# Start-up reordering of the first groups across PE, ACT and DVE, with PE warm-up matmuls and an earlier first transpose of the quantised activations

A Trainium2 kernel in raw Bass, reviewed for correctness before it was run.

## The reference

~~~python
import numpy as np
import jax
import jax.numpy as jnp
def _softmax(x, axis=-1):
    return jax.nn.softmax(x, axis=axis)
def _gelu(x):
    return jax.nn.gelu(x, approximate=True)
def _silu(x):
    return jax.nn.silu(x)
def _sigmoid(x):
    return jax.nn.sigmoid(x)
def _layernorm(x, axis=-1, eps=1e-05):
    m = jnp.mean(x, axis=axis, keepdims=True)
    v = jnp.var(x, axis=axis, keepdims=True)
    return (x - m) / jnp.sqrt(v + eps)
def _scatter_add(tgt, idx, src, axis=0):
    return tgt.at[idx].add(src)
def _segment_sum(src, seg, n):
    return jax.ops.segment_sum(src, seg, n)
kernel_name = 'mk_adaln_d1_jaxref_r8_967b26'
def setup_inputs(seed: int=0):
    np.random.seed(seed)
    _w = jnp.asarray
    def _L0_attn_setup():
        import jax, jax.numpy as jnp
        import numpy as np
        B, T, C = (2, 256, 128)
        NHEADS = 16
        HEAD_DIM = C // NHEADS
        THETA = 10000.0
        SCALE_BASE = 512.0
        GN_EPS = 1e-05
        def _rotate_half(x):
            x1 = x[..., 0::2]
            x2 = x[..., 1::2]
            return jnp.stack([-x2, x1], axis=-1).reshape(x.shape)
        def _rope_xpos(q, k, T):
            d = q.shape[-1]
            half = jnp.arange(0, d, 2, dtype=jnp.float32)
            inv_freq = 1.0 / THETA ** (half / d)
            t = jnp.arange(T, dtype=jnp.float32)
            freqs = t[:, None] * inv_freq[None, :]
            freqs = jnp.repeat(freqs, 2, axis=-1)
            scale_vec = (half + 0.4 * d) / (1.4 * d)
            power = (t - T // 2) / SCALE_BASE
            scale = scale_vec[None, :] ** power[:, None]
            scale = jnp.repeat(scale, 2, axis=-1)
            cos, sin = (jnp.cos(freqs), jnp.sin(freqs))
            q = q * (cos * scale) + _rotate_half(q) * (sin * scale)
            k = k * (cos / scale) + _rotate_half(k) * (sin / scale)
            return (q, k)
        def _decay_mask(T):
            gamma = 1.0 - 2.0 ** (-5.0 - jnp.arange(NHEADS, dtype=jnp.float32))
            idx = jnp.arange(T)
            diff = idx[:, None] - idx[None, :]
            causal = diff >= 0
            expn = jnp.where(causal, diff, 0).astype(jnp.float32)
            return jnp.where(causal[None], gamma[:, None, None] ** expn[None], 0.0)
        key = jax.random.key(seed)
        ks = jax.random.split(key, 4)
        s = 0.02
        return {'x': jax.random.normal(ks[0], (B, T, C), jnp.float32), 'w_qkv': jax.random.normal(ks[1], (3 * C, C), jnp.float32) * s, 'w_gated': jax.random.normal(ks[2], (C, C), jnp.float32) * s, 'w_proj': jax.random.normal(ks[3], (C, C), jnp.float32) * s, 'gn_weight': jnp.ones((C,), jnp.float32), 'gn_bias': jnp.zeros((C,), jnp.float32)}
    _L0_attn_in = _L0_attn_setup()
    def _L0_ffn_setup():
        import jax, jax.numpy as jnp
        import numpy as np
        B, S, IN, OUT = (4, 1024, 128, 128)
        EPS = 1e-06
        def _xla_quantized_matmul(x2d, weight_q, weight_scale):
            amax = jnp.max(jnp.abs(x2d), axis=-1, keepdims=True)
            x_scale = jnp.maximum(amax, EPS) / 127.0
            x_q = jnp.clip(jnp.round(x2d / x_scale), -128, 127).astype(jnp.int8)
            acc = jax.lax.dot_general(x_q, weight_q, (((1,), (1,)), ((), ())), preferred_element_type=jnp.int32)
            return acc.astype(jnp.float32) * x_scale * weight_scale[None, :]
        key = jax.random.key(seed)
        k1, k2, k3, k4 = jax.random.split(key, 4)
        x = jax.random.normal(k1, (B, S, IN), dtype=jnp.float32)
        weight_q = jax.random.randint(k2, (OUT, IN), -128, 128, dtype=jnp.int32).astype(jnp.int8)
        weight_scale = jax.random.uniform(k3, (OUT,), dtype=jnp.float32, minval=0.001, maxval=0.01)
        bias = jax.random.normal(k4, (OUT,), dtype=jnp.float32) * 0.01
        return {'x': x, 'weight_q': weight_q, 'weight_scale': weight_scale, 'bias': bias}
    _L0_ffn_in = _L0_ffn_setup()
    _L0_c = _w((lambda *s: np.random.randn(*s).astype(np.float32) * 0.05)(1, 128))
    _L0_wmod = _w((lambda *s: np.random.randn(*s).astype(np.float32) * 0.05)(128, 6 * 128) * 128 ** (-0.5))
    _d = {'L0_attn_x': _L0_attn_in['x'], 'L0_attn_w_qkv': _L0_attn_in['w_qkv'], 'L0_attn_w_gated': _L0_attn_in['w_gated'], 'L0_attn_w_proj': _L0_attn_in['w_proj'], 'L0_attn_gn_weight': _L0_attn_in['gn_weight'], 'L0_attn_gn_bias': _L0_attn_in['gn_bias'], 'L0_ffn_weight_q': _L0_ffn_in['weight_q'], 'L0_ffn_weight_scale': _L0_ffn_in['weight_scale'], 'L0_ffn_bias': _L0_ffn_in['bias'], 'L0_c': _L0_c, 'L0_wmod': _L0_wmod}
    _x0 = _d['L0_attn_x']
    _d['L0_attn_x'] = jax.random.normal(jax.random.fold_in(jax.random.key(seed), 1), (1, 2048, 128), dtype=_x0.dtype)
    del _x0
    return _d
def reference(L0_attn_x, L0_attn_w_qkv, L0_attn_w_gated, L0_attn_w_proj, L0_attn_gn_weight, L0_attn_gn_bias, L0_ffn_weight_q, L0_ffn_weight_scale, L0_ffn_bias, L0_c, L0_wmod):
    def _L0_attn_ref(x, w_qkv, w_gated, w_proj, gn_weight, gn_bias):
        import jax, jax.numpy as jnp
        import numpy as np
        B, T, C = (2, 256, 128)
        NHEADS = 16
        HEAD_DIM = C // NHEADS
        THETA = 10000.0
        SCALE_BASE = 512.0
        GN_EPS = 1e-05
        def _rotate_half(x):
            x1 = x[..., 0::2]
            x2 = x[..., 1::2]
            return jnp.stack([-x2, x1], axis=-1).reshape(x.shape)
        def _rope_xpos(q, k, T):
            d = q.shape[-1]
            half = jnp.arange(0, d, 2, dtype=jnp.float32)
            inv_freq = 1.0 / THETA ** (half / d)
            t = jnp.arange(T, dtype=jnp.float32)
            freqs = t[:, None] * inv_freq[None, :]
            freqs = jnp.repeat(freqs, 2, axis=-1)
            scale_vec = (half + 0.4 * d) / (1.4 * d)
            power = (t - T // 2) / SCALE_BASE
            scale = scale_vec[None, :] ** power[:, None]
            scale = jnp.repeat(scale, 2, axis=-1)
            cos, sin = (jnp.cos(freqs), jnp.sin(freqs))
            q = q * (cos * scale) + _rotate_half(q) * (sin * scale)
            k = k * (cos / scale) + _rotate_half(k) * (sin / scale)
            return (q, k)
        def _decay_mask(T):
            gamma = 1.0 - 2.0 ** (-5.0 - jnp.arange(NHEADS, dtype=jnp.float32))
            idx = jnp.arange(T)
            diff = idx[:, None] - idx[None, :]
            causal = diff >= 0
            expn = jnp.where(causal, diff, 0).astype(jnp.float32)
            return jnp.where(causal[None], gamma[:, None, None] ** expn[None], 0.0)
        Bx, Tx, Cx = x.shape
        qkv = x @ w_qkv.T
        q, k, v = jnp.split(qkv, 3, axis=-1)
        def to_heads(u):
            return u.reshape(Bx, Tx, NHEADS, HEAD_DIM).transpose(0, 2, 1, 3)
        q, k, v = (to_heads(q), to_heads(k), to_heads(v))
        q, k = _rope_xpos(q, k, Tx)
        mask = _decay_mask(Tx)
        scores = jnp.einsum('bhtd,bhsd->bhts', q, k) * HEAD_DIM ** (-0.5)
        scores = scores * mask[None]
        y = jnp.einsum('bhts,bhsd->bhtd', scores, v)
        y = y.transpose(0, 2, 1, 3).reshape(Bx, Tx, Cx)
        yt = y.transpose(0, 2, 1).reshape(Bx, NHEADS, HEAD_DIM, Tx)
        mean = yt.mean(axis=(2, 3), keepdims=True)
        var = yt.var(axis=(2, 3), keepdims=True)
        yn = (yt - mean) / jnp.sqrt(var + GN_EPS)
        yn = yn.reshape(Bx, Cx, Tx)
        yn = yn * gn_weight[None, :, None] + gn_bias[None, :, None]
        yn = yn.transpose(0, 2, 1)
        out = jax.nn.silu(x @ w_gated.T) * yn
        return out @ w_proj.T
    def _L0_ffn_ref(x, weight_q, weight_scale, bias):
        import jax, jax.numpy as jnp
        import numpy as np
        B, S, IN, OUT = (4, 1024, 128, 128)
        EPS = 1e-06
        def _xla_quantized_matmul(x2d, weight_q, weight_scale):
            amax = jnp.max(jnp.abs(x2d), axis=-1, keepdims=True)
            x_scale = jnp.maximum(amax, EPS) / 127.0
            x_q = jnp.clip(jnp.round(x2d / x_scale), -128, 127).astype(jnp.int8)
            acc = jax.lax.dot_general(x_q, weight_q, (((1,), (1,)), ((), ())), preferred_element_type=jnp.int32)
            return acc.astype(jnp.float32) * x_scale * weight_scale[None, :]
        orig_shape = x.shape
        x2d = x.reshape(-1, orig_shape[-1])
        out = _xla_quantized_matmul(x2d, weight_q, weight_scale)
        out = out.reshape(*orig_shape[:-1], out.shape[-1])
        out = out + bias
        return out
    x = L0_attn_x
    mod = (_silu(L0_c) @ L0_wmod).reshape(L0_c.shape[0], 6, 1, -1)
    sa, ca, ga, sb, cb, gb = (mod[:, 0], mod[:, 1], mod[:, 2], mod[:, 3], mod[:, 4], mod[:, 5])
    ga = (2 * (ga >= 0) - 1) * jnp.maximum(jnp.abs(ga), 0.25)
    gb = (2 * (gb >= 0) - 1) * jnp.maximum(jnp.abs(gb), 0.25)
    h = _layernorm(x, axis=-1) * (1 + ca) + sa
    x = x + ga * _L0_attn_ref(h, L0_attn_w_qkv, L0_attn_w_gated, L0_attn_w_proj, L0_attn_gn_weight, L0_attn_gn_bias)
    h = _layernorm(x, axis=-1) * (1 + cb) + sb
    x = x + gb * _L0_ffn_ref(h, L0_ffn_weight_q, L0_ffn_weight_scale, L0_ffn_bias)
    return x
_drawn_inputs = setup_inputs
def setup_inputs(seed=0):
    import zlib
    import numpy as np
    out = dict(_drawn_inputs(seed))
    spreads = {'L0_attn_gn_weight': (1.0, 0.6), 'L0_attn_gn_bias': (0.0, 0.8)}
    factors = {'L0_attn_w_qkv': 6.682,
     'L0_attn_w_gated': 6.633,
     'L0_attn_w_proj': 6.669,
     'L0_ffn_bias': 38.667}
    for name, (base, spread) in spreads.items():
        noise = np.random.default_rng([zlib.crc32(name.encode()), seed]).standard_normal(out[name].shape)
        drawn = base * np.exp(spread * noise) if base else spread * noise
        out[name] = jnp.asarray(drawn.astype(out[name].dtype))
    for name, factor in factors.items():
        out[name] = (out[name] * factor).astype(out[name].dtype)
    return out
~~~

## The kernel before

This version passed the check below.

Parts that the change does not touch are left out, as marked.

~~~python
from contextlib import ExitStack
import numpy as np
import concourse.bass as bass
from concourse import mybir
F32 = mybir.dt.float32
BF16 = mybir.dt.bfloat16
I32 = mybir.dt.int32
ALU = mybir.AluOpType
ACT = mybir.ActivationFunctionType
AX = mybir.AxisListType
P = 128
T = 2048
C = 128
H, D = 16, 8
L = 32
NJ = P // L
NG = H // NJ
TILES = T // P
GT = 2
GROUPS = TILES // GT
GW = GT * P
NC = GW // L
SLOTS = NC + 1
LN_EPS = 1e-5
Q_EPS = 1e-6
Q_MAX = 127.0
ROUND = 12582912.0
WIDTHS = dict(ident=P, ropec=TILES * 2 * D, ropes=TILES * 2 * D, mask=P, qdec=L, vdec=H, jmask=NJ, kmask=L,
              decay=SLOTS, heads=P)
AT, _n = {}, 0
for _k, _w in WIDTHS.items():
    AT[_k] = (_n, _n + _w)
    _n += _w
CONSTS = _n
def constants():
    gamma = 1.0 - 2.0 ** (-5.0 - np.arange(H))
    half = np.arange(0, D, 2, dtype=np.float32)
    inv_freq = (np.float32(1.0) / np.float32(10000.0) ** (half / np.float32(D))).astype(np.float32)
    t = np.arange(T, dtype=np.float32)
    angle = (t[:, None] * inv_freq[None, :]).astype(np.float32).astype(np.float64)
    scale = ((half + 0.4 * D) / (1.4 * D))[None, :].astype(np.float64) ** ((t - T // 2) / 512.0)[:, None]
    cos, sin = np.cos(angle), np.sin(angle)
    def table(first, second):
        return np.concatenate([first, second], axis=1)
    ropec = np.stack([table(cos * scale, cos * scale), table(cos / scale, cos / scale)], axis=1)
    ropes = np.stack([table(-sin * scale, sin * scale), table(-sin / scale, sin / scale)], axis=1)
    by_tile = lambda a: a.reshape(TILES, P, 2 * D).transpose(1, 0, 2).reshape(P, TILES * 2 * D)
    p = np.arange(P)
    pos = np.arange(L)
    head_of = p // D
    j, s = p // L, p % L
    head = NJ * np.arange(NG)[None, :] + j[:, None]
    mask = (pos[None, None, :] >= s[:, None, None]) * gamma[head][:, :, None] ** (-float(L)) * D ** -0.5
    c = {
        "ident": np.eye(P),
        "ropec": by_tile(ropec),
        "ropes": by_tile(ropes),
        "mask": mask.reshape(P, P),
        "qdec": gamma[head_of][:, None] ** pos[None, :],
        "vdec": gamma[None, :] ** (L - p % L)[:, None],
        "jmask": (head_of % NJ)[:, None] == np.arange(NJ)[None, :],
        "kmask": ((head_of % NJ)[:, None] == (pos // D)[None, :]) * D ** -0.5,
        "decay": np.where(np.arange(SLOTS)[None, :] == 0, 0.0, gamma[head_of][:, None] ** float(L)),
        "heads": (head_of[:, None] == head_of[None, :]) / float(D),
    }
    return np.concatenate([np.asarray(c[k], np.float32) for k in WIDTHS], axis=1)
def build(nc, x, wqkv, wgate, wproj, gnw, gnb, wq8, wscale, fbias, cvec, wmod, consts, out):
    with ExitStack() as ctx:
        def sb(name, shape, dt=F32):
            return ctx.enter_context(nc.sbuf_tensor(name, shape, dt))
        def sem(name):
            return ctx.enter_context(nc.semaphore(name))
        X = sb("X", [P, TILES, C])
        K = sb("K", [P, CONSTS])
        Wqkv = sb("Wqkv", [C, 3 * C])
        Wg = sb("Wg", [C, C])
        Wp = sb("Wp", [C, C])
        Wmod = sb("Wmod", [C, 6 * C])
        Gn = sb("Gn", [C, 2])
        Cc = sb("Cc", [C, 1])
        W8 = sb("W8", [C, C], I32)
        Frow = sb("Frow", [P, 2, C])
        const = {k: K[:, a:b] for k, (a, b) in AT.items()}
        expo = sb("expo", [P, GT])
        silu_c = sb("silu_c", [C, 1])
        silu_b = sb("silu_b", [C, P])
        mcol = sb("mcol", [C, 2])
        mrow = sb("mrow", [P, 4, C])
        gate_abs = sb("gate_abs", [P, 2, C])
        gate_sgn = sb("gate_sgn", [P, 2, C])
        gate_big = sb("gate_big", [P, 2, C])
        gate = sb("gate", [P, 2, C])
        cb1 = sb("cb1", [P, C])
        WpG = sb("WpG", [C, C])
        gscale = sb("gscale", [P, C])
        gbias = sb("gbias", [P, C])
        wf0 = sb("wf0", [C, C])
        wf = sb("wf", [C, C])
        wf1 = sb("wf1", [C, C])
        wf2 = sb("wf2", [C, C])
        wpart = sb("wpart", [C, 3, C], BF16)
        st1 = sb("st1", [P, TILES, 6])
        mv1 = sb("mv1", [P, TILES, 2])
        ve1 = sb("ve1", [P, TILES])
        rs1 = sb("rs1", [P, TILES])
        XN = sb("XN", [P, 2, GT, C])
        HT = sb("HT", [C, 2, GW])
        SG = sb("SG", [C, T])
        T1 = sb("T1", [P, 2, 2 * C])
        T2 = sb("T2", [P, 2, 2 * C])
        QK = sb("QK", [P, 2, GT, 2 * C])
        VD = sb("VD", [P, 2, GT, C])
        QG = sb("QG", [C, 2, NG, GW])
        KX = sb("KX", [C, 2, NC, NJ, L])
        VX = sb("VX", [P, 2, NC, NG, L])
        VB = sb("VB", [P, 2, GT, NJ, C])
        AM = sb("AM", [P, 3, NJ * P])
        KV = sb("KV", [C, 2, L, SLOTS])
        SC = sb("SC", [C, 2, L, SLOTS])
        DEC = sb("DEC", [C, L, SLOTS])
        Y = sb("Y", [C, T])
        SGY = sb("SGY", [C, T])
# ... lines 123 to 130 left out
        WA = sb("WA", [C, C])
        WB = sb("WB", [C, C])
# ... lines 133 to 136 left out
        XB = sb("XB", [P, 6, GT, C])
# ... lines 138 to 142 left out
        Z = sb("Z", [P, 2, GT, C])
        ZC = sb("ZC", [P, 2, GT, C])
# ... lines 145 to 148 left out
        U = sb("U", [P, 2, GT, C])
        rbias = sb("rbias", [P, 2])
        XQ = sb("XQ", [C, 2, GW], BF16)
        OUT = sb("OUT", [P, 2, GT, C])
        def bank(name):
            return ctx.enter_context(nc.psum_tensor(name, [P, 512], F32))
        pH = bank("pH")
        pQ = [bank("pQ0"), bank("pQ1")]
        pR = bank("pR")
        pK = bank("pK")
        pA = [bank("pA0"), bank("pA1")]
        pY = bank("pY")
        pP = [pA[0], pA[1], pY, pH]
        pU = [pR, pK]
        pF = [pQ[0], pQ[1]]
        x_loaded = [sem(f"x_loaded{g}") for g in range(GROUPS)]
        consts_loaded = sem("consts_loaded")
        ident_loaded = sem("ident_loaded")
        mod_loaded = sem("mod_loaded")
        mod_rows_loaded = sem("mod_rows_loaded")
        weights_loaded = sem("weights_loaded")
        out_weights_loaded = sem("out_weights_loaded")
        dve_set = sem("dve_set")
        qg_zeroed, vb_zeroed, vx_zeroed = sem("qg_zeroed"), sem("vb_zeroed"), sem("vx_zeroed")
        silu_ready, silu_rows = sem("silu_ready"), sem("silu_rows")
        mod_psum, mcol_ready, mrow_ready = sem("mod_psum"), sem("mcol_ready"), sem("mrow_ready")
        mod_step = sem("mod_step")
        gates_ready = sem("gates_ready")
        ln1_stats, ln1_mv, ln1_ve, ln1_rstd = sem("ln1_stats"), sem("ln1_mv"), sem("ln1_ve"), sem("ln1_rstd")
        xn_ready, ht_psum, ht_ready = sem("xn_ready"), sem("ht_psum"), sem("ht_ready")
        qkv_psum, qkv_read = sem("qkv_psum"), sem("qkv_read")
        g_psum, g_ready = sem("g_psum"), sem("g_ready")
        rope_parts, qk_ready, vd_ready = sem("rope_parts"), sem("qk_ready"), sem("vd_ready")
        qt_psum, kt_psum, kx_ready = sem("qt_psum"), sem("kt_psum"), sem("kx_ready")
        qg_ready = sem("qg_ready")
        vb_loaded = [sem("vb_loaded0"), sem("vb_loaded1")]
        vx_ready = sem("vx_ready")
        kv_psum, kv_ready, states_ready = sem("kv_psum"), sem("kv_ready"), sem("states_ready")
        a_psum, a_ready, y_partial = sem("a_psum"), sem("a_ready"), sem("y_partial")
        y_psum, y_ready, gn_stats = sem("y_psum"), sem("y_ready"), sem("gn_stats")
        gn_step, gn_psum, gn_ve, gn_rstd = sem("gn_step"), sem("gn_psum"), sem("gn_ve"), sem("gn_rstd")
        gate_ready, prep_step, gated_y = sem("gate_ready"), sem("prep_step"), sem("gated_y")
        wa_ready, wb_ready = sem("wa_ready"), sem("wb_ready")
        proj_psum, x2_ready = sem("proj_psum"), sem("x2_ready")
        xb_ready = sem("xb_ready")
        ln2_stats, ln2_mv, ln2_ve, ln2_rstd = sem("ln2_stats"), sem("ln2_mv"), sem("ln2_ve"), sem("ln2_rstd")
        nb2_ready = sem("nb2_ready")
        z_ready, zc_ready, h2_ready = sem("z_ready"), sem("zc_ready"), sem("h2_ready")
        amax_ready, xs_ready, rx_ready = sem("amax_ready"), sem("xs_ready"), sem("rx_ready")
        u_ready, u_psum, xq_ready = sem("u_ready"), sem("u_psum"), sem("xq_ready")
        ffn_psum, out_ready = sem("ffn_psum"), sem("out_ready")
        out_stored = [sem("out_stored0"), sem("out_stored1")]
        x_tiles = x.rearrange("(n p) c -> p n c", p=P)
        out_tiles = out.rearrange("(n p) c -> p n c", p=P)
        block = ctx.enter_context(nc.Block())
        @block.sync
        def _(sp):
            def load_x(g):
                sp.dma_start(X[:, GT * g:GT * g + GT, :], x_tiles[:, GT * g:GT * g + GT, :]).then_inc(x_loaded[g], 16)
            load_x(0)
            sp.dma_start(Cc[:], cvec).then_inc(mod_loaded, 16)
            sp.dma_start(Wmod[:, 0:2 * C], wmod[:, 0:2 * C]).then_inc(mod_loaded, 16)
            sp.dma_start(K[:, 0:P], consts[:, 0:P]).then_inc(ident_loaded, 16)
            sp.dma_start(Wqkv[:], wqkv).then_inc(weights_loaded, 16)
            load_x(1)
            sp.dma_start(K[:, P:CONSTS], consts[:, P:CONSTS]).then_inc(consts_loaded, 16)
            sp.dma_start(Wg[:], wgate).then_inc(weights_loaded, 16)
            load_x(2)
            sp.dma_start(Wmod[:, 2 * C:6 * C], wmod[:, 2 * C:6 * C]).then_inc(mod_rows_loaded, 16)
            for g in range(3, GROUPS):
                load_x(g)
# ... lines 220 to 225 left out
            def spread_v(g):
# ... lines 227 to 230 left out
                for m in range(NJ):
                    rows = slice(L * m, L * m + L)
                    sp.dma_start(VB[rows, b, :, m, :], VD[rows, b, :, :]).then_inc(vb_loaded[b], 16)
            sp.wait_ge(vb_zeroed, 1)
            for g in range(GROUPS):
# ... lines 236 to 242 left out
        def _(pool):
# ... lines 244 to 247 left out
            def ln1_root(g):
                t = slice(GT * g, GT * g + GT)
                pool.wait_ge(ln1_mv, GT * (g + 1))
                pool.tensor_scalar(ve1[:, t], mv1[:, t, 1], LN_EPS, None, ALU.add).then_inc(ln1_ve, 1)
                pool.wait_ge(ln1_ve, g + 1)
                pool.tensor_tensor(rs1[:, t], ve1[:, t], expo[:], ALU.pow).then_inc(ln1_rstd, 1)
            def ln2_root(g):
                t = slice(GT * g, GT * g + GT)
                pool.wait_ge(ln2_ve, g + 1)
                pool.tensor_tensor(rs2[:, t], ve2[:, t], expo[:], ALU.pow).then_inc(ln2_rstd, 1)
# ... lines 258 to 265 left out
            def gate_y(g):
                pool.wait_ge(y_ready, g + 1)
                pool.wait_ge(g_ready, g + 1)
                t = slice(GW * g, GW * g + GW)
                pool.tensor_tensor(SGY[:, t], Y[:, t], SG[:, t], ALU.mult).then_inc(gated_y, 1)
            def gated_weights():
# ... lines 272 to 281 left out
            def split_weights(k):
# ... lines 283 to 285 left out
                if after is None:
                    ins.then_inc(gates_ready, 1)
                else:
                    ins.then_inc(prep_step, 1)
                    pool.wait_ge(prep_step, 4 + 2 * k)
                    pool.tensor_tensor(after[:], rest[:], wpart[:, part, :], ALU.subtract).then_inc(prep_step, 1)
            pool.memset(QG[:, 0], 0.0)
            ln1_root(0)
            ln1_root(1)
            pool.memset(QG[:, 1], 0.0).then_inc(qg_zeroed, 1)
            add_rotations(0)
            ln1_root(2)
# ... lines 298 to 335 left out
        def _(act):
            act.wait_ge(mod_loaded, 32)
            act.activation(silu_c[:], Cc[:], ACT.Silu).then_inc(silu_ready, 1)
            def norm_in(g):
                b = g % 2
                act.wait_ge(mcol_ready, 2)
                act.wait_ge(ht_psum, g + 1)
                if g >= 2:
                    act.wait_ge(g_psum, g - 1)
                act.activation(HT[:, b, :], pH[:, 0:GW], ACT.Identity, bias=mcol[:, 0:1], scale=mcol[:, 1:2])\
                    .then_inc(ht_ready, 1)
            def gate_in(g):
                act.wait_ge(g_psum, g + 1)
                act.activation(SG[:, GW * g:GW * g + GW], pH[:, GW:2 * GW], ACT.Silu).then_inc(g_ready, 1)
            def spread_k(g):
                act.wait_ge(consts_loaded, 16)
                act.wait_ge(kt_psum, g + 1)
                if g >= 2:
                    act.wait_ge(a_psum, GT * (g - 1))
                for j in range(NJ):
                    act.activation(KX[:, g % 2, :, j, :], pK[:, 0:GW].rearrange("p (n t) -> p n t", t=L), ACT.Copy,
                                   scale=const["jmask"][:, j:j + 1])\
                        .then_inc(kx_ready, 1)
            def spread_v(g):
                b = g % 2
                act.wait_ge(vx_zeroed, 1)
                act.wait_ge(vd_ready, GT * (g + 1))
                if g >= 2:
                    act.wait_ge(y_psum, g - 1)
                src = VD[:, b].rearrange("p i (q c) -> p i q c", q=NG)
                for m in range(NJ):
                    for j in range(NJ):
                        act.copy(VX[L * j:L * j + L, b, m::NJ, :, D * j:D * j + D],
                                 src[L * m:L * m + L, :, :, D * j:D * j + D]).then_inc(vx_ready, 1)
            def spread_q(g):
                act.wait_ge(qg_zeroed, 1)
                act.wait_ge(qt_psum, g + 1)
                if g >= 2:
                    act.wait_ge(y_psum, g - 1)
                for q in range(NG):
                    rows = slice(L * q, L * q + L)
                    act.copy(QG[rows, g % 2, q, :], pR[rows, 0:GW]).then_inc(qg_ready, 1)
            norm_in(0)
            gate_in(0)
            norm_in(1)
            spread_q(0)
            spread_k(0)
            gate_in(1)
            act.wait_ge(mod_psum, 2)
            act.copy(mrow[:], pY[:].rearrange("p (a c) -> p a c", a=4)).then_inc(mrow_ready, 1)
            spread_v(0)
            norm_in(2)
            for g in range(GROUPS):
                if g + 1 < GROUPS:
                    spread_v(g + 1)
                    spread_q(g + 1)
                    spread_k(g + 1)
                if g + 2 < GROUPS:
                    gate_in(g + 2)
                if g + 3 < GROUPS:
                    norm_in(g + 3)
            def keep_x2(g):
                act.wait_ge(proj_psum, g + 1)
                if g >= 4:
                    act.wait_ge(xb_ready, g - 3)
                    act.wait_ge(zc_ready, g - 3)
                act.copy(X2[:, g % 4], pP[g % 4][:, 0:GW].rearrange("p (i c) -> p i c", i=GT)).then_inc(x2_ready, 1)
            def normed_x(g):
                act.wait_ge(nb2_ready, g + 1)
                if g >= 2:
                    act.wait_ge(zc_ready, g - 1)
                for i in range(GT):
                    n = GT * g + i
                    act.activation(Z[:, g % 2, i, :], X2[:, g % 4, i, :], ACT.Identity, bias=nb2[:, n:n + 1],
                                   scale=rs2[:, n:n + 1]).then_inc(z_ready, 1)
            def quantize(g):
                b = g % 2
# ... lines 413 to 419 left out
            def unbias(g):
                b = g % 2
                act.wait_ge(u_psum, g + 1)
                if g >= 2:
                    act.wait_ge(ffn_psum, g - 1)
                act.activation(XQ[:, b, :], pU[b][:, 0:GW], ACT.Identity, bias=rbias[:, 1:2]).then_inc(xq_ready, 1)
            act.wait_ge(gates_ready, 2)
            act.wait_ge(gn_rstd, 1)
# ... lines 428 to 446 left out
        def _(dve):
# ... lines 448 to 491 left out
            def decay_y(g):
                dve.wait_ge(y_psum, g + 1)
                dve.tensor_tensor(Y[:, GW * g:GW * g + GW].rearrange("p (n t) -> p n t", t=L),
                                  pY[:, 0:GW].rearrange("p (n t) -> p n t", t=L),
                                  const["qdec"][:, None, :].to_broadcast([C, NC, L]), ALU.mult).then_inc(y_ready, 1)
            def states(g):
# ... lines 498 to 500 left out
                if g == 0:
                    dve.memset(KV[:, 0, :, 0:1], 0.0).then_inc(kv_ready, 1)
                else:
                    dve.wait_ge(states_ready, g)
                    dve.tensor_copy(KV[:, b, :, 0], SC[:, 1 - b, :, NC]).then_inc(kv_ready, 1)
                dve.wait_ge(kv_psum, g + 1)
                dve.tensor_tensor(KV[:, b, :, 1:SLOTS].rearrange("p e n -> p n e"),
                                  pR[:, GW:2 * GW].rearrange("p (n e) -> p n e", e=L),
                                  const["kmask"][:, None, :].to_broadcast([C, NC, L]), ALU.mult).then_inc(kv_ready, 1)
                dve.wait_ge(kv_ready, 2 * (g + 1))
                dve.tensor_tensor_scan(SC[:, b].rearrange("p e n -> p (e n)"), DEC[:].rearrange("p e n -> p (e n)"),
                                       KV[:, b].rearrange("p e n -> p (e n)"), 0.0, ALU.mult, ALU.add)\
                    .then_inc(states_ready, 1)
            def mask_scores(n):
                dve.wait_ge(a_psum, n + 1)
                if n >= 3:
                    dve.wait_ge(y_partial, n - 2)
                dve.tensor_tensor(AM[:, n % 3, :].rearrange("p (m t) -> p m t", m=NJ),
                                  pA[n % 2][:].rearrange("p (m t) -> p m t", m=NJ),
                                  const["mask"][:, None, :].to_broadcast([P, NJ, P]), ALU.mult).then_inc(a_ready, 1)
            def group_stats(g):
                dve.wait_ge(y_ready, g + 1)
                dve.bn_stats(gst[:, g, :], Y[:, GW * g:GW * g + GW]).then_inc(gn_stats, 1)
            def gates():
                dve.wait_ge(mrow_ready, 1)
                raw = mrow[:, ::3, :]
                dve.scalar_tensor_tensor(gate_abs[:], raw, -1.0, raw, ALU.mult, ALU.max).then_inc(mod_step, 1)
                dve.tensor_scalar(gate_sgn[:], raw, 0.0, 2.0, ALU.is_ge, ALU.mult).then_inc(mod_step, 1)
                dve.tensor_scalar(cb1[:], mrow[:, 2, :], 1.0, None, ALU.add).then_inc(mod_step, 1)
                dve.wait_ge(out_weights_loaded, 16 * 6)
                dve.tensor_copy(wf0[:], W8[:]).then_inc(mod_step, 1)
                dve.wait_ge(mod_step, 6)
                dve.tensor_scalar(gate_big[:], gate_abs[:], 0.25, None, ALU.max).then_inc(mod_step, 1)
                dve.wait_ge(mod_step, 7)
                dve.scalar_tensor_tensor(gate[:], gate_sgn[:], -1.0, gate_big[:], ALU.add, ALU.mult)\
                    .then_inc(gate_ready, 1)
            dve.memset(VB[:], 0.0).then_inc(vb_zeroed, 1)
            ln1(0)
            ln1_apply(0)
            dve.wait_ge(mod_psum, 1)
            dve.tensor_copy(mcol[:, 0:1], pA[0][:, 0:1]).then_inc(mcol_ready, 1)
            dve.tensor_scalar(mcol[:, 1:2], pA[0][:, 1:2], 1.0, None, ALU.add).then_inc(mcol_ready, 1)
            ln1(1)
            dve.wait_ge(silu_ready, 1)
            dve.memset(silu_b[:], 1.0).then_inc(mod_step, 1)
            dve.wait_ge(mod_step, 1)
            dve.tensor_scalar(silu_b[:], silu_b[:], silu_c[:], None, ALU.mult).then_inc(silu_rows, 1)
            dve.wait_ge(consts_loaded, 16)
            dve.tensor_copy(DEC[:], const["decay"][:, None, :].to_broadcast([C, L, SLOTS])).then_inc(mod_step, 1)
            ln1_apply(1)
            for i in range(GT):
                rope(0, i)
            ln1(2)
            for i in range(GT):
                rope(1, i)
            ln1_apply(2)
            mask_scores(0)
            mask_scores(1)
            dve.wait_ge(mod_step, 2)
            states(0)
            ln1(3)
            for g in range(GROUPS):
                if g >= 1:
                    mask_scores(GT * g)
                    group_stats(g - 1)
                    mask_scores(GT * g + 1)
                if g + 3 < GROUPS:
                    ln1_apply(g + 3)
                if g + 2 < GROUPS:
                    rope(g + 2, 0)
                if g + 1 < GROUPS:
                    states(g + 1)
                if g + 2 < GROUPS:
                    rope(g + 2, 1)
                if g + 4 < GROUPS:
                    ln1(g + 4)
                if g == 1:
                    gates()
                decay_y(g)
            group_stats(GROUPS - 1)
            dve.wait_ge(gn_stats, GROUPS)
            dve.bn_aggr(gmv[:], gst[:].rearrange("p g s -> p (g s)")).then_inc(gn_step, 1)
            dve.wait_ge(gn_step, 1)
            dve.scalar_tensor_tensor(ge2[:, 1:2], gmv[:, 0:1], gmv[:, 0:1], gmv[:, 1:2], ALU.mult, ALU.add)
            dve.tensor_scalar(ge2[:, 0:1], gmv[:, 0:1], -1.0, None, ALU.mult).then_inc(gn_step, 1)
            dve.wait_ge(gn_psum, 1)
            dve.tensor_copy(ghead[:], pR[:, 0:2]).then_inc(gn_step, 1)
            dve.wait_ge(gn_step, 3)
            dve.tensor_tensor(gsq[:], ghead[:, 0:1], ghead[:, 0:1], ALU.mult).then_inc(gn_step, 1)
# ... lines 590 to 598 left out
            def shift(g):
                t = slice(GT * g, GT * g + GT)
                dve.wait_ge(ln2_rstd, g + 1)
                dve.scalar_tensor_tensor(nb2[:, t], mv2[:, t, 0], -1.0, rs2[:, t], ALU.mult, ALU.mult)\
                    .then_inc(nb2_ready, 1)
            def ln2(g):
# ... lines 605 to 611 left out
                if g >= 1:
                    shift(g - 1)
                t = slice(GT * g, GT * g + GT)
                dve.wait_ge(ln2_mv, GT * (g + 1))
                dve.tensor_scalar(ve2[:, t], mv2[:, t, 1], LN_EPS, None, ALU.add).then_inc(ln2_ve, 1)
# ... lines 617 to 630 left out
            def absmax(g):
                t = slice(GT * g, GT * g + GT)
                dve.wait_ge(h2_ready, g + 1)
                dve.tensor_reduce(am[:, t], H2[:, g % 3], AX.X, ALU.max, apply_absolute_value=True)\
                    .then_inc(amax_ready, 1)
            def scale(g):
                t = slice(GT * g, GT * g + GT)
                dve.wait_ge(amax_ready, g + 1)
                dve.tensor_scalar(xs[:, t], am[:, t], Q_EPS, 1.0 / Q_MAX, ALU.max, ALU.mult).then_inc(xs_ready, 1)
            def inverse(g):
                t = slice(GT * g, GT * g + GT)
                dve.wait_ge(xs_ready, g + 1)
                dve.reciprocal(rx[:, t], xs[:, t]).then_inc(rx_ready, 1)
            for g in range(GROUPS):
                ln2(g)
                if g >= 2:
                    absmax(g - 2)
                    if g >= 4:
                        finish(g - 4, 0)
                    scale(g - 2)
                    if g >= 4:
                        finish(g - 4, 1)
                    inverse(g - 2)
                if g >= 1:
                    modulate(g - 1)
            last = GROUPS - 1
            shift(last)
            absmax(last - 1)
            modulate(last)
            scale(last - 1)
            finish(last - 3, 0)
            inverse(last - 1)
            finish(last - 3, 1)
            absmax(last)
            scale(last)
            inverse(last)
            for g in range(last - 2, GROUPS):
                for i in range(GT):
                    finish(g, i)
        @block.tensor
        def _(pe):
            ident = const["ident"]
            pe.wait_ge(mod_loaded, 32)
            pe.wait_ge(silu_ready, 1)
            pe.matmul(pA[0][:, 0:1], Wmod[:, 0:C], silu_c[:], start=True, stop=True)
            pe.matmul(pA[0][:, 1:2], Wmod[:, C:2 * C], silu_c[:], start=True, stop=True).then_inc(mod_psum, 1)
            def transpose_x(g):
                pe.wait_ge(ident_loaded, 16)
                pe.wait_ge(xn_ready, GT * (g + 1))
                if g >= 1:
                    pe.wait_ge(g_ready, g)
                for i in range(GT):
                    ins = pe.transpose(pH[:, P * i:P * i + P], XN[:, g % 2, i, :], ident)
                ins.then_inc(ht_psum, 1)
            def project_qkv(g, i):
                n = GT * g + i
                pe.wait_ge(weights_loaded, 32)
                pe.wait_ge(ht_ready, g + 1)
                if n >= 2:
                    pe.wait_ge(vd_ready, n - 1)
                pe.matmul(pQ[n % 2][:, 0:3 * C], HT[:, g % 2, P * i:P * i + P], Wqkv[:], start=True, stop=True)\
                    .then_inc(qkv_psum, 1)
            def project_gate(g):
                pe.matmul(pH[:, GW:2 * GW], Wg[:], HT[:, g % 2, :], start=True, stop=True).then_inc(g_psum, 1)
            def transpose_qk(g):
                b = g % 2
                if g >= 1:
                    pe.wait_ge(kv_ready, 2 * g)
                    pe.wait_ge(kx_ready, NJ * g)
                for i in range(GT):
                    pe.wait_ge(qk_ready, GT * g + i + 1)
                    ins = pe.transpose(pR[:, P * i:P * i + P], QK[:, b, i, 0:C], ident)
                ins.then_inc(qt_psum, 1)
                for i in range(GT):
                    ins = pe.transpose(pK[:, P * i:P * i + P], QK[:, b, i, C:2 * C], ident)
                ins.then_inc(kt_psum, 1)
            def chunk_states(g):
                b = g % 2
                pe.wait_ge(vb_loaded[b], 16 * NJ * (g // 2 + 1))
                pe.wait_ge(qg_ready, NG * (g + 1))
                for i in range(GT):
                    for q in range(NG):
                        ch = slice(L * q, L * q + L)
                        ins = pe.matmul(pR[ch, GW + P * i:GW + P * i + P], QK[:, b, i, C + L * q:C + L * q + L],
                                        VB[:, b, i, :, ch], start=True, stop=True)
                ins.then_inc(kv_psum, 1)
            def scores(g, i):
                b, n = g % 2, GT * g + i
                if n >= 2:
                    pe.wait_ge(a_ready, n - 1)
                for m in range(NJ):
                    t = slice(P * i + L * m, P * i + L * m + L)
                    ins = pe.matmul(pA[n % 2][:, P * m:P * m + P],
                                    KX[:, b, NJ * i + m, :, :].rearrange("p j s -> p (j s)"), QG[:, b, :, t],
                                    start=True, stop=True)
                ins.then_inc(a_psum, 1)
            def times_v(g, i):
                b, n = g % 2, GT * g + i
                pe.wait_ge(a_ready, n + 1)
                for m in range(NJ):
                    k = NJ * i + m
                    for q in range(NG):
                        ins = pe.matmul(pY[L * q:L * q + L, L * k:L * k + L], VX[:, b, k, q, :],
                                        AM[:, n % 3, P * m + L * q:P * m + L * q + L],
                                        start=(k == 0), stop=False, skip_group_check=True)
                ins.then_inc(y_partial, 1)
            def times_states(g):
                b = g % 2
                for k in range(NC):
                    for q in range(NG):
                        ins = pe.matmul(pY[L * q:L * q + L, L * k:L * k + L], SC[:, b, :, k],
                                        QG[:, b, q, L * k:L * k + L], start=False, stop=True, skip_group_check=True)
                ins.then_inc(y_psum, 1)
            transpose_x(0)
            for i in range(GT):
                project_qkv(0, i)
            project_gate(0)
            transpose_x(1)
            transpose_qk(0)
            for i in range(GT):
                project_qkv(1, i)
            project_gate(1)
            pe.wait_ge(mod_rows_loaded, 16)
            pe.wait_ge(silu_rows, 1)
            pe.matmul(pY[:], silu_b[:], Wmod[:, 2 * C:6 * C], start=True, stop=True).then_inc(mod_psum, 1)
            pe.wait_ge(mcol_ready, 2)
            for g in range(GROUPS):
                pe.wait_ge(qg_ready, NG * (g + 1))
                pe.wait_ge(kx_ready, NJ * (g + 1))
                scores(g, 0)
                if g == 0:
                    transpose_x(2)
                    scores(g, 1)
                    chunk_states(0)
                    transpose_qk(1)
                    pe.wait_ge(mrow_ready, 1)
                else:
                    if g + 1 < GROUPS:
                        transpose_qk(g + 1)
                    scores(g, 1)
                    pe.wait_ge(y_ready, g)
                pe.wait_ge(vx_ready, NJ * NJ * (g + 1))
                times_v(g, 0)
                if g + 2 < GROUPS:
                    project_qkv(g + 2, 0)
                times_v(g, 1)
                if g + 1 < GROUPS:
                    chunk_states(g + 1)
                if g + 2 < GROUPS:
                    project_qkv(g + 2, 1)
                    project_gate(g + 2)
                pe.wait_ge(states_ready, g + 1)
                times_states(g)
                if g + 3 < GROUPS:
                    transpose_x(g + 3)
            def residual(g):
                b = g % 4
                if g == 2:
                    pe.wait_ge(y_ready, GROUPS)
                if g >= 4:
                    pe.wait_ge(x2_ready, g - 3)
                pe.matmul(pP[b][:, 0:GW], ident, X[:, GT * g:GT * g + GT, :].rearrange("p i c -> p (i c)"),
                          start=True, stop=False, skip_group_check=True)
            def project_out(g):
                b = g % 4
                pe.wait_ge(gated_y, g + 1)
                for i in range(GT):
                    t = slice(GW * g + P * i, GW * g + P * i + P)
                    dst = pP[b][:, P * i:P * i + P]
                    pe.matmul(dst, SG[:, t], WB[:], start=False, stop=False, skip_group_check=True)
                    ins = pe.matmul(dst, SGY[:, t], WA[:], start=False, stop=True, skip_group_check=True)
                ins.then_inc(proj_psum, 1)
            def transpose_u(g):
                b = g % 2
                pe.wait_ge(u_ready, GT * (g + 1))
                if g >= 2:
                    pe.wait_ge(xq_ready, g - 1)
                for i in range(GT):
                    ins = pe.transpose(pU[b][:, P * i:P * i + P], U[:, b, i, :], ident)
                ins.then_inc(u_psum, 1)
            def feed_forward(g):
                b = g % 2
                pe.wait_ge(xq_ready, g + 1)
                if g >= 2:
                    pe.wait_ge(out_ready, GT * (g - 1))
                for i in range(GT):
                    for w in range(3):
                        ins = pe.matmul(pF[b][:, P * i:P * i + P], XQ[:, b, P * i:P * i + P], wpart[:, w, :],
                                        start=(w == 0), stop=(w == 2))
                ins.then_inc(ffn_psum, 1)
            for g in (3, 0, 1):
                residual(g)
            pe.wait_ge(gn_step, 2)
            pe.matmul(pR[:, 0:2], const["heads"], ge2[:], start=True, stop=True).then_inc(gn_psum, 1)
            residual(2)
            pe.wait_ge(wb_ready, 1)
            pe.wait_ge(wa_ready, 1)
            for g in range(GROUPS):
                if g >= 4:
                    residual(g)
                project_out(g)
            pe.wait_ge(gates_ready, 4)
            for g in range(GROUPS - 3):
                transpose_u(g)
                feed_forward(g)
            transpose_u(GROUPS - 3)
            transpose_u(GROUPS - 2)
            feed_forward(GROUPS - 3)
            transpose_u(GROUPS - 1)
            feed_forward(GROUPS - 2)
            feed_forward(GROUPS - 1)
def kernel(**inputs):
    import concourse.bacc as bacc
    from concourse.bass_utils import run_bass_kernel_spmd as run
    a = {k: np.asarray(v) for k, v in inputs.items()}
    order = np.arange(C).reshape(H, D // 2, 2).transpose(0, 2, 1).reshape(C)
    rows = np.concatenate([order, C + order, 2 * C + np.arange(C)])
    arrays = {
        "x": a["L0_attn_x"].reshape(T, C),
        "wqkv": a["L0_attn_w_qkv"][rows].T,
        "wgate": a["L0_attn_w_gated"].T,
        "wproj": a["L0_attn_w_proj"].T,
        "gnw": a["L0_attn_gn_weight"].reshape(C, 1),
        "gnb": a["L0_attn_gn_bias"].reshape(C, 1),
        "wq8": a["L0_ffn_weight_q"].astype(np.int32).T,
        "wscale": a["L0_ffn_weight_scale"],
        "fbias": a["L0_ffn_bias"],
        "cvec": a["L0_c"].reshape(C, 1),
        "wmod": a["L0_wmod"],
        "consts": constants(),
    }
    arrays = {k: np.ascontiguousarray(v) for k, v in arrays.items()}
    nc = bacc.Bacc("TRN2", target_bir_lowering=False, num_devices=1)
    args = [nc.dram_tensor(k, v.shape, mybir.dt.from_np(v.dtype), kind="ExternalInput").ap() for k, v in arrays.items()]
    out = nc.dram_tensor("out", (T, C), F32, kind="ExternalOutput").ap()
# ... lines 866 to 869 left out
~~~

## The change

The change shortens the start of the kernel. TensorE runs twelve throw-away matmuls on a zeroed tile while the first loads are in flight, so that its clock is up when real work arrives. VectorE takes over the first group's copy of Q into `QG`, and the gate projections of the first two groups move off the path from layer norm to scores. Near the end, the first transpose of `U` is issued before the last output projection, so that the quantised feed-forward starts sooner.

~~~diff
--- before.py
+++ after.py
@@ -23,8 +23,9 @@
 SLOTS = NC + 1
 LN_EPS = 1e-5
 Q_EPS = 1e-6
 Q_MAX = 127.0
+WARM = 12
 ROUND = 12582912.0
 WIDTHS = dict(ident=P, ropec=TILES * 2 * D, ropes=TILES * 2 * D, mask=P, qdec=L, vdec=H, jmask=NJ, kmask=L,
               decay=SLOTS, heads=P)
 AT, _n = {}, 0
@@ -81,8 +82,9 @@
         W8 = sb("W8", [C, C], I32)
         Frow = sb("Frow", [P, 2, C])
         const = {k: K[:, a:b] for k, (a, b) in AT.items()}
         expo = sb("expo", [P, GT])
+        warm = sb("warm", [P, P])
         silu_c = sb("silu_c", [C, 1])
         silu_b = sb("silu_b", [C, P])
         mcol = sb("mcol", [C, 2])
         mrow = sb("mrow", [P, 4, C])
@@ -179,9 +181,10 @@
         qkv_psum, qkv_read = sem("qkv_psum"), sem("qkv_read")
         g_psum, g_ready = sem("g_psum"), sem("g_ready")
         rope_parts, qk_ready, vd_ready = sem("rope_parts"), sem("qk_ready"), sem("vd_ready")
         qt_psum, kt_psum, kx_ready = sem("qt_psum"), sem("kt_psum"), sem("kx_ready")
-        qg_ready = sem("qg_ready")
+        qg_first, qg_ready = sem("qg_first"), sem("qg_ready")
+        warm_zeroed = sem("warm_zeroed")
         vb_loaded = [sem("vb_loaded0"), sem("vb_loaded1")]
         vx_ready = sem("vx_ready")
         kv_psum, kv_ready, states_ready = sem("kv_psum"), sem("kv_ready"), sem("states_ready")
         a_psum, a_ready, y_partial = sem("a_psum"), sem("a_ready"), sem("y_partial")
@@ -375,12 +378,11 @@
                 for q in range(NG):
                     rows = slice(L * q, L * q + L)
                     act.copy(QG[rows, g % 2, q, :], pR[rows, 0:GW]).then_inc(qg_ready, 1)
             norm_in(0)
+            norm_in(1)
+            spread_k(0)
             gate_in(0)
-            norm_in(1)
-            spread_q(0)
-            spread_k(0)
             gate_in(1)
             act.wait_ge(mod_psum, 2)
             act.copy(mrow[:], pY[:].rearrange("p (a c) -> p a c", a=4)).then_inc(mrow_ready, 1)
             spread_v(0)
@@ -533,8 +535,9 @@
                 dve.tensor_scalar(gate_big[:], gate_abs[:], 0.25, None, ALU.max).then_inc(mod_step, 1)
                 dve.wait_ge(mod_step, 7)
                 dve.scalar_tensor_tensor(gate[:], gate_sgn[:], -1.0, gate_big[:], ALU.add, ALU.mult)\
                     .then_inc(gate_ready, 1)
+            dve.memset(warm[:], 0.0).then_inc(warm_zeroed, 1)
             dve.memset(VB[:], 0.0).then_inc(vb_zeroed, 1)
             ln1(0)
             ln1_apply(0)
             dve.wait_ge(mod_psum, 1)
@@ -550,8 +553,13 @@
             ln1_apply(1)
             for i in range(GT):
                 rope(0, i)
             ln1(2)
+            dve.wait_ge(qt_psum, 1)
+            dve.wait_ge(qg_zeroed, 1)
+            for q in range(NG):
+                rows = slice(L * q, L * q + L)
+                dve.tensor_copy(QG[rows, 0, q, :], pR[rows, 0:GW]).then_inc(qg_first, 1)
             for i in range(GT):
                 rope(1, i)
             ln1_apply(2)
             mask_scores(0)
@@ -669,16 +677,21 @@
                     finish(g, i)
         @block.tensor
         def _(pe):
             ident = const["ident"]
+            pe.wait_ge(warm_zeroed, 1)
+            for _ in range(WARM):
+                pe.matmul(pA[1][:, 0:P], warm[:], warm[:], start=True, stop=True)
             pe.wait_ge(mod_loaded, 32)
             pe.wait_ge(silu_ready, 1)
             pe.matmul(pA[0][:, 0:1], Wmod[:, 0:C], silu_c[:], start=True, stop=True)
             pe.matmul(pA[0][:, 1:2], Wmod[:, C:2 * C], silu_c[:], start=True, stop=True).then_inc(mod_psum, 1)
             def transpose_x(g):
                 pe.wait_ge(ident_loaded, 16)
                 pe.wait_ge(xn_ready, GT * (g + 1))
-                if g >= 1:
+                if g == 1:
+                    pe.wait_ge(ht_ready, 1)
+                if g >= 2:
                     pe.wait_ge(g_ready, g)
                 for i in range(GT):
                     ins = pe.transpose(pH[:, P * i:P * i + P], XN[:, g % 2, i, :], ident)
                 ins.then_inc(ht_psum, 1)
@@ -689,9 +702,17 @@
                 if n >= 2:
                     pe.wait_ge(vd_ready, n - 1)
                 pe.matmul(pQ[n % 2][:, 0:3 * C], HT[:, g % 2, P * i:P * i + P], Wqkv[:], start=True, stop=True)\
                     .then_inc(qkv_psum, 1)
+            def q_spread(g):
+                if g == 0:
+                    pe.wait_ge(qg_first, NG)
+                else:
+                    pe.wait_ge(qg_ready, NG * g)
             def project_gate(g):
+                pe.wait_ge(ht_ready, max(g + 1, 2))
+                if g >= 1:
+                    pe.wait_ge(g_ready, g)
                 pe.matmul(pH[:, GW:2 * GW], Wg[:], HT[:, g % 2, :], start=True, stop=True).then_inc(g_psum, 1)
             def transpose_qk(g):
                 b = g % 2
                 if g >= 1:
@@ -706,9 +727,9 @@
                 ins.then_inc(kt_psum, 1)
             def chunk_states(g):
                 b = g % 2
                 pe.wait_ge(vb_loaded[b], 16 * NJ * (g // 2 + 1))
-                pe.wait_ge(qg_ready, NG * (g + 1))
+                q_spread(g)
                 for i in range(GT):
                     for q in range(NG):
                         ch = slice(L * q, L * q + L)
                         ins = pe.matmul(pR[ch, GW + P * i:GW + P * i + P], QK[:, b, i, C + L * q:C + L * q + L],
@@ -743,26 +764,26 @@
                 ins.then_inc(y_psum, 1)
             transpose_x(0)
             for i in range(GT):
                 project_qkv(0, i)
-            project_gate(0)
             transpose_x(1)
             transpose_qk(0)
-            for i in range(GT):
-                project_qkv(1, i)
-            project_gate(1)
-            pe.wait_ge(mod_rows_loaded, 16)
-            pe.wait_ge(silu_rows, 1)
-            pe.matmul(pY[:], silu_b[:], Wmod[:, 2 * C:6 * C], start=True, stop=True).then_inc(mod_psum, 1)
+            project_qkv(1, 0)
+            project_gate(0)
+            project_qkv(1, 1)
             pe.wait_ge(mcol_ready, 2)
             for g in range(GROUPS):
-                pe.wait_ge(qg_ready, NG * (g + 1))
+                q_spread(g)
                 pe.wait_ge(kx_ready, NJ * (g + 1))
                 scores(g, 0)
                 if g == 0:
-                    transpose_x(2)
+                    pe.wait_ge(mod_rows_loaded, 16)
+                    pe.wait_ge(silu_rows, 1)
+                    pe.matmul(pY[:], silu_b[:], Wmod[:, 2 * C:6 * C], start=True, stop=True).then_inc(mod_psum, 1)
+                    project_gate(1)
                     scores(g, 1)
                     chunk_states(0)
+                    transpose_x(2)
                     transpose_qk(1)
                     pe.wait_ge(mrow_ready, 1)
                 else:
                     if g + 1 < GROUPS:
@@ -828,11 +849,14 @@
             for g in range(GROUPS):
                 if g >= 4:
                     residual(g)
                 project_out(g)
+                if g == GROUPS - 2:
+                    transpose_u(0)
             pe.wait_ge(gates_ready, 4)
             for g in range(GROUPS - 3):
-                transpose_u(g)
+                if g >= 1:
+                    transpose_u(g)
                 feed_forward(g)
             transpose_u(GROUPS - 3)
             transpose_u(GROUPS - 2)
             feed_forward(GROUPS - 3)
~~~

## The check

The check is the build for the chip, then a run in the instruction-level simulator with its race detector on. The run must end, and the outputs must be finite and agree with the reference within bounds. The ways it can end:

A. it passes
B. a data race: two accesses to the same memory (SBUF, PSUM or DRAM) that nothing orders, a PSUM bank conflict among them
C. a semaphore race: a wait that different increments can meet, or an increment or clear that is not ordered with a wait and can change what the wait sees
D. deadlock or hang: instructions wait on each other for ever, whether the build finds the cycle, the simulator stops, or the run times out
E. NaN or inf turns up in an output or on the way
F. wrong values: finite, but they differ from the reference by more than the check allows
G. a read of memory that was never written or still holds another tile's data, or an access out of bounds
H. the build refuses the kernel: no space, an operand or instruction that the hardware rules do not allow, or a check of the builder such as low-precision accumulation
I. the chip stops the program with an error

## The review, before the run

**Warm-up.** `warm` is written whole by the DVE memset, and PE waits on `warm_zeroed`. The twelve matmuls write `pA[1][:, 0:P]`, which nothing reads before `scores(0, 1)` rewrites all four 128-column blocks with `start=True`. That rewrite comes from the same in-order engine. The `mcol` matmuls use `pA[0]`, and `scores(0, 0)` still follows `pe.wait_ge(mcol_ready, 2)`. Safe.

**Bank `pH`.** This bank carries the most reordering.
- `transpose_x(1)` now waits `ht_ready` 1, so `norm_in(0)` has read columns 0:256. No gate result is in the bank yet.
- `project_gate(0)` waits `ht_ready` max(1, 2) = 2, so `norm_in(1)` is no longer reading when PE writes the upper half.
- `project_gate(1)` waits `g_ready` 1, which is `gate_in(0)`.
- `transpose_x(2)` waits `g_ready` 2, which is `gate_in(1)`.
- Later groups keep both waits. No PE write meets an ACT read in this bank.

**`HT` reuse.** `norm_in(2)` waits `g_psum` 1. `project_gate(0)` still follows both `project_qkv(0, i)` on PE, so `HT[:, 0]` is free. Likewise `g_psum` 2 covers `project_qkv(1, 1)`.

**`QG` and `pR`.**
- DVE waits `qt_psum` 1 and `qg_zeroed` 1, then makes four copies, giving `qg_first` = 4.
- PE waits `NG` = 4 in `q_spread(0)` before `scores(0, 0)`. This also covers the later writes to `pR` by `chunk_states(0)` and `transpose_qk(1)`.
- ACT's `spread_q` now runs for groups 1 to 7, so `qg_ready` reaches 28. The waits are `NG * g`, at most 28.
- `transpose_qk(g + 1)` follows `q_spread(g)`, so the earlier Q has been copied out.
- ACT's rewrite of `QG[:, 0]` in group 2 waits `y_psum` 1. That is behind PE's wait on `qg_first`, which orders it after the DVE writes.
- The copies use 32-aligned partitions and move fp32 from PSUM to SBUF. They are legal and exact.

**Deadlock at the start.**
- ACT order is `norm_in(0)`, `norm_in(1)`, `spread_k(0)`, `gate_in(0)`, `gate_in(1)`, `mrow`, `spread_v(0)`, `norm_in(2)`.
- PE order is `transpose_x(0)`, QKV 0, `transpose_x(1)`, `transpose_qk(0)`, `project_qkv(1, 0)`, `project_gate(0)`, `project_qkv(1, 1)`, `scores(0, 0)`, the `pY` matmul, `project_gate(1)`, `scores(0, 1)`, `chunk_states(0)`, `transpose_x(2)`, `transpose_qk(1)`.
- `spread_k(0)` needs `kt_psum` 1, and `gate_in(0)` needs `project_gate(0)`. `project_gate(1)` needs `g_ready` 1 and `gate_in(1)` needs `g_psum` 2. Each producer comes earlier.
- DVE's new wait on `qt_psum` needs `rope(0, *)` and Pool's `add_rotations(0)`. Neither needs `rope(1, *)`.
- `transpose_x(2)` needs `ln1_apply(2)`, which DVE issues before `mask_scores(0)`. `states(0)` needs `chunk_states(0)`, which waits for no mask.

**`pY`.** The modulation matmul comes before `pe.wait_ge(mrow_ready, 1)` and `times_v(0, 0)`, and ACT's `mrow` copy waits `mod_psum` 2. Safe.

**`transpose_u(0)`, the place deserving least trust.**
- It now sits before `project_out(7)` and waits `u_ready` 2, so ACT must reach `quantize(0)` without needing `proj_psum` 8. ACT's issue order there is left out.
- DVE's `inverse(0)` runs in trip 2 and needs only early groups.
- DVE's `finish(0, ...)` in trip 4 already forces `unbias(0)`, and so `quantize(0)`, ahead of `normed_x(4)`, because `shift(4)` comes later on DVE. A pipelined ACT order puts `keep_x2(7)`, the only ACT step that waits for `proj_psum` 8, after that.
- `residual(7)` needs only `x2_ready` 4.
- `pU[0]` is `pR`, whose last reader (`ghead`) precedes `gn_rstd` and the `wa_ready`/`wb_ready` waits. The four `pP` banks are others.
- The later loop skips only g = 0, so each `transpose_u` runs once.

**Remaining checks.** SBUF grows by 512 bytes per partition and two semaphores are added; both are small. Arithmetic is unchanged. A hidden wait on `qg_ready` would break the new count, but the visible users were all converted.

Chances: A 90, B 3, C 1, D 4, E 0.3, F 0.7, G 0.4, H 0.5, I 0.1.

Forecast: A.

## The result

The version passed the check.

## Which parts matter

Each of these was run through the same check:

- the change without its part at lines 537 to 554 (from `dve.memset(VB[:], 0.0).then_inc(vb_zeroed, 1)`) of the kernel before: deadlocked ("DeadlockException: Deadlock detected! / simulate(): machine quiescent with 62 timeline(s) still parked — deadlock: /   core 0 I-1327: parked on DeviceAcquire { device: Engine { engine: PE, component: WAIT_STAGE }, role: OTHER, parts: DeviceParts { mask: 65535, mode: 0 } }")
- the change without its part at lines 747 to 834 (from `project_gate(0)`) of the kernel before: deadlocked ("DeadlockException: Deadlock detected! / simulate(): machine quiescent with 14 timeline(s) still parked — deadlock: /   core 0 I-1361: parked on DeviceAcquire { device: Engine { engine: PE, component: WAIT_STAGE }, role: OTHER, parts: DeviceParts { mask: 65535, mode: 0 } }")

## Why

The reordered version holds because each moved step kept, or was given, a wait that fits its new place.

**Bank `pH` and the gate projections.** `transpose_x(g)` writes the lower half and `project_gate(g)` the upper; ACT reads them in `norm_in` and `gate_in`. On PE, `transpose_x(1)` now stands before `project_gate(0)`. The helper carries `pe.wait_ge(ht_ready, max(g + 1, 2))`, so PE writes no gate result while `norm_in(1)` still reads the bank. For the bank, `transpose_x(1)` waits `ht_ready` 1 alone, since no gate result is pending. Its old wait, `g_ready` 1, would need `gate_in(0)`, and so a `project_gate(0)` that stands later on PE; that slip was not run.

The run that left out the part from line 747 decides how tight this pairing is. There PE keeps the old order: QKV of group 0, `project_gate(0)`, then `transpose_x(1)`. `project_gate(0)` waits for `ht_ready` 2. The second increment comes from ACT's `norm_in(1)`, which waits for `ht_psum` 2, raised by `transpose_x(1)`. That stands behind the waiting instruction on PE, so neither moves. The simulator reported "machine quiescent with 14 timeline(s) still parked" at I-1361.

The numbers agree, if each call takes one number. In the other run PE's parked instruction is I-1327, taken to be its first wait. The seven DVE calls missing there (one memset, two waits, four copies) move that wait to I-1334. After it come 12 warm-up matmuls, two waits, two matmuls, two waits, two transposes, and twice two waits and a matmul. The 27th number further, I-1361, is the `ht_ready` wait of `project_gate(0)`.

**The first Q copy.** PE writes `pR`, DVE copies it to `QG`, and PE reads that in `scores(0, 0)`. DVE waits `dve.wait_ge(qt_psum, 1)` and `dve.wait_ge(qg_zeroed, 1)`, then gives four increments of `qg_first`. PE waits `pe.wait_ge(qg_first, NG)`, with NG = 4. The same wait holds back `chunk_states(0)` and `transpose_qk(1)`, which write `pR` again. ACT now copies groups 1 to 7, giving 28 on `qg_ready`; the largest wait is 4 × 7 = 28. An unconverted `NG * (g + 1)` would stall PE in the first trip already: it would ask for 4, which `spread_q(1)` gives after `transpose_qk(1)`, and that stands later on PE (not run alone). In the last trip it would ask for 32.

**Warm-up.** `pe.wait_ge(warm_zeroed, 1)` is the first PE instruction. The run that left out the DVE part from line 537 has neither the memset that raises `warm_zeroed` nor the copies that raise `qg_first`. PE waits for an increment that no instruction gives. The message names a PE wait, and code order makes `warm_zeroed` the first unmet one. Since both pieces went together, the run does not separate them. The warm-up result in `pA[1]` is rewritten by `scores(0, 1)` with `start=True`, so it reaches no output.

**The early `transpose_u(0)`.** It waits `u_ready` 2 and writes `pR`, whose `ghead` copy lies far behind. The later loop skips g = 0 through `if g >= 1:`, so each group is transposed once. ACT's issue order in this phase is left out above. That the run ended shows that `u_ready` 2 does not depend on the last projection. No run isolates this move: it belonged to the part left out from line 747, but that run stopped long before it.

What stays open is whether each new wait is needed on its own. In particular, the waits on `g_ready` in `project_gate` were not removed singly.

## On a chip

The pass does not show that the warm-up raises the PE clock: the Trainium skill's page "TensorE: Matmul & The Clock Gate" gives a window of about 3.4 µs of activity, while twelve 128-column matmuls at its cold bf16 gap of about 107 ns last only about 1.3 µs. No fp32 gap is stated there, and no timing of this kernel on a chip is shown. The results do not depend on it, since the code overwrites `pA[1]` before anything reads it.

## The review in hindsight

The forecast of A was right. The steps that decided it were the bank-by-bank pass over `pH`, the count of 28 increments of `qg_ready` against waits of at most 28, and the two start-up orders written side by side.

There is one real gap. In the `pH` list the review says that `project_gate(0)` waits for 2 "so `norm_in(1)` is no longer reading". That treats the wait only as protection. In the deadlock paragraph, `project_gate(0)` appears as a producer for `gate_in(0)`, but its own need for `norm_in(1)`, and through it `transpose_x(1)`, is not paired out. The listed PE order does close it, because `transpose_x(1)` stands earlier. The run with the old PE order stopped on exactly this dependence.

The place named for least trust, `transpose_u(0)`, held. The review had to infer part of ACT's order there, since those lines are left out.

## What to carry to other kernels

When a step is moved on one engine and gains a wait, trace that wait through the other engine back to its producer, and check that the producer stands earlier in the first engine's order. Here the new wait with the old order deadlocked, and the new wait with the new order passed. When part of one semaphore's increments moves to another engine under a new semaphore, as with `qg_ready` and `qg_first`, recount every wait against what each semaphore now receives, and check for each wait which instruction gives the count and whether it can run before the wait is met. A warm-up step guarded by a semaphore is part of the program's progress: leave out its producer and the engine has a wait that nothing can meet.
